# A change to a kernel

A Trainium2 kernel in raw Bass. Each change is traced through the code before it is run; then its result is given, and at the end why.

## The inputs

From the reference program:

~~~python
kernel_name = 'mk_cond_resid_d1_seqx_r2_45fdf4'
_drawn_inputs = setup_inputs
def setup_inputs(seed: int=0):
    np.random.seed(seed)
    _w = jnp.asarray
    def _rec_inputs():
        import jax
        import jax.numpy as jnp
        _rk = jax.random.key(seed)
        x = -0.000125 + 0.9999 * jax.random.normal(jax.random.fold_in(_rk, 1), (32, 512, 512), jnp.float32)
        _lenS = 512 - jax.random.randint(jax.random.fold_in(_rk, 7), (32,), 0, max(1, 512 // 4) + 1, jnp.int32)
        _lenS2 = 512 - jax.random.randint(jax.random.fold_in(_rk, 8), (32,), 0, max(1, 512 // 4) + 1, jnp.int32)
        cond_1024 = -0.00493535 + 1.00056 * jax.random.normal(jax.random.fold_in(_rk, 11), (32, 512), jnp.float32)
        return (x, cond_1024)
    x, cond_1024 = _rec_inputs()
    def _L0_cond_setup():
        import jax, jax.numpy as jnp
        import numpy as np
        import math
        N, T, D, H = (64, 256, 512, 512)
        key = jax.random.key(seed)
        k1, k2, k3, k4 = jax.random.split(key, 4)
        x = jax.random.normal(k1, (N, T, D), dtype=jnp.float32)
        h0 = jax.random.normal(k2, (N, H), dtype=jnp.float32)
        Wx = jax.random.normal(k3, (D, 4 * H), dtype=jnp.float32) / math.sqrt(D)
        Wh = jax.random.normal(k4, (H, 4 * H), dtype=jnp.float32) / math.sqrt(H)
        b = jnp.zeros((4 * H,), dtype=jnp.float32)
        return {'x': x, 'h0': h0, 'Wx': Wx, 'Wh': Wh, 'b': b}
    _L0_cond_all = _L0_cond_setup()
    _L0_cond_in = {k: v for k, v in _L0_cond_all.items() if k in ('Wx', 'Wh', 'b')}
    del _L0_cond_all
    return {'x': x, 'cond_1024': cond_1024, 'L0_cond_Wx': _L0_cond_in['Wx'], 'L0_cond_Wh': _L0_cond_in['Wh'], 'L0_cond_b': _L0_cond_in['b']}
def setup_inputs(seed=0):
    import zlib
    import numpy as np
    out = dict(_drawn_inputs(seed))
    spreads = {'L0_cond_b': (0.0, 0.1)}
    factors = {}
    for name, (base, spread) in spreads.items():
        noise = np.random.default_rng([zlib.crc32(name.encode()), seed]).standard_normal(out[name].shape)
        drawn = base * np.exp(spread * noise) if base else spread * noise
        out[name] = jnp.asarray(drawn.astype(out[name].dtype))
    for name, factor in factors.items():
        out[name] = (out[name] * factor).astype(out[name].dtype)
    return out
~~~

## The kernel

This version passes the check below.

~~~python
from contextlib import ExitStack
import concourse.bass as bass
from concourse import mybir
ALU = mybir.AluOpType
ACT = mybir.ActivationFunctionType
F32 = mybir.dt.float32
F16 = mybir.dt.float16
P = 128
GATES = 4
WSCALE = 64.0
CHUNK = 8
GROUP = 4
SLOTS = 4
BODY = 4
PLAIN = 16
PAIR0, GROUP0 = PLAIN // 2, PLAIN // GROUP
P_A11, P_S1, P_S2, P_A12, P_S3, P_S4, P_A22 = range(7)
W_B11, W_B12, W_B21, W_B22 = P_A11, 7, P_A12, P_S4
EARLY, LATE = slice(0, 3), slice(3, 7)
W_PLACE = {W_B11: (0, 0), W_B12: (0, 1), W_B21: (2, 0), W_B22: (2, 1),
           P_S3: (2, 1), P_S1: (0, 1), P_S2: (0, 0), P_A22: (2, 0)}
FORMED = tuple((n, k) for n in (P_S3, P_S1, P_S2, P_A22) for k in range(2))
FORM_AT = (0, 1, 2, 2, 3, 4, 5, 6)
CAST_AT = (3, 4, 5, 6, 7, 8, 9, 10)
REST_AT = (6, 7, 8, 9, 10, 11, 12, 14)
BIAS_AT = 13
HALVED = (0, 6, 7)
A11, S1, S2, A21, A12, S3, S4, A22 = range(8)
F_EARLY, F_LATE = slice(0, 3), slice(4, 8)
def lstm_residual(nc, x, h0, w_x, w_h, bias, out):
    N, T, D = x.shape
    H = h0.shape[1]
    J = D // P
    assert D == H and J * N == P and w_x.shape[1] == GATES * H
    G = GATES * P
    HALF = G // 2
    B = P // 2
    RING = CHUNK * SLOTS
    CHUNKS = T // CHUNK
    assert T % CHUNK == 0 and CHUNK == 2 * GROUP and CHUNKS > SLOTS and GROUP == 4 and BODY == 4
    X_DMA = 16 * J
    UNSCALE = 1.0 / WSCALE
    x_v = [x[:, :, j * P:(j + 1) * P] for j in range(J)]
    out_v = [out[:, :, j * P:(j + 1) * P] for j in range(J)]
    w_v = [w.rearrange("(p k) c -> k p c", k=J)[k] for w in (w_x, w_h) for k in range(J)]
    with ExitStack() as ctx:
        def sb(name, shape, dt):
            return ctx.enter_context(nc.sbuf_tensor(name, shape, dt))
        def psum(name, shape, dt):
            return ctx.enter_context(nc.psum_tensor(name, shape, dt))
        def sem(name):
            return ctx.enter_context(nc.semaphore(name))
        xw_hi = sb("xw_hi", [P, 8, 2, J, HALF], F16)
        xw_lo = sb("xw_lo", [P, 8, 2, J, HALF], F16)
        hw_hi = sb("hw_hi", [P, J, J, G], F16)
        hw_lo = sb("hw_lo", [P, J, J, G], F16)
        w_raw = sb("w_raw", [P, 2 * J, GATES * H], F32)
        bias_rows = sb("bias_rows", [P, G], F32)
        spread = sb("spread", [P, P], F32)
        bias_scaled = sb("bias_scaled", [P, G], F32)
        bias_diff = sb("bias_diff", [P, HALF], F32)
        zeros = sb("zeros", [P, G], F16)
        x_ring = sb("x_ring", [P, RING * P], F32)
        h0_raw = sb("h0_raw", [P, P], F32)
        x_now = sb("x_now", [P, GROUP * P], F32)
        x_blocks = sb("x_blocks", [P, 2, 2, 8, B], F32)
        xT_hi = sb("xT_hi", [P, 2, 7, B], F16)
        xT_lo = sb("xT_lo", [P, 2, 7, B], F16)
        xp_hi = sb("xp_hi", [P, GROUP, J, N], F16)
        xp_lo = sb("xp_lo", [P, GROUP, J, N], F16)
        h_hi = sb("h_hi", [P, P], F16)
        h_lo = sb("h_lo", [P, P], F16)
        h_full = sb("h_full", [P, GROUP, P], F32)
        hT_hi = sb("hT_hi", [P, P], F16)
        hT_lo = sb("hT_lo", [P, P], F16)
        i_f = sb("i_f", [P, 2 * P], F32)
        g_gate = sb("g_gate", [P, P], F32)
        s1t1 = sb("s1t1", [P, HALF], F32)
        o_gate = sb("o_gate", [P, P], F32)
        c_state = sb("c_state", [P, P], F32)
        i_g = sb("i_g", [P, P], F32)
        f_c = sb("f_c", [P, P], F32)
        tanh_c = sb("tanh_c", [P, P], F32)
        even = [psum(f"even{p}", [P, G], F32) for p in range(2)]
        odd = [psum(f"odd{p}", [P, G], F32) for p in range(2)]
        s1t1_sum = psum("s1t1_sum", [P, G], F32)
        plain_even = psum("plain_even", [P, G], F32)
        plain_odd = psum("plain_odd", [P, G], F32)
        IF, OG = slice(0, HALF), slice(HALF, G)
        w_loaded = [sem(f"w_loaded{n}") for n in range(2 * J)]
        w_half_loaded = {n: sem(f"w_half_loaded{n}") for n in HALVED}
        bias_cleared = sem("bias_cleared")
        spread_zeroed = sem("spread_zeroed")
        spread_ready = sem("spread_ready")
        bias_spread = sem("bias_spread")
        bias_ready = sem("bias_ready")
        bias_loaded = sem("bias_loaded")
        h0_loaded = sem("h0_loaded")
        x_first_loaded = sem("x_first_loaded")
        x_loaded = sem("x_loaded")
        out_stored = sem("out_stored")
        w_diff_ready = sem("w_diff_ready")
        xw_hi_ready = [sem(f"xw_hi_ready{n}") for n in range(8)]
        xw_lo_ready = [sem(f"xw_lo_ready{n}") for n in range(8)]
        hw_hi_ready = sem("hw_hi_ready")
        hw_lo_ready = sem("hw_lo_ready")
        bias_diff_ready = sem("bias_diff_ready")
        zeros_ready = sem("zeros_ready")
        banks_open = sem("banks_open")
        c_zeroed = sem("c_zeroed")
        x_now_ready = sem("x_now_ready")
        x_blocks_ready = sem("x_blocks_ready")
        xp_hi_ready = sem("xp_hi_ready")
        xp_ready = sem("xp_ready")
        plain_seeded = sem("plain_seeded")
        early_hi_ready = sem("early_hi_ready")
        early_ready = sem("early_ready")
        late_hi_ready = sem("late_hi_ready")
        late_ready = sem("late_ready")
        a11_done = sem("a11_done")
        s1_done = sem("s1_done")
        s2_done = sem("s2_done")
        s3_done = sem("s3_done")
        a22_done = sem("a22_done")
        seeded = sem("seeded")
        if_even_ready = sem("if_even_ready")
        s1t1_seeded = sem("s1t1_seeded")
        s1t1_ready = sem("s1t1_ready")
        og_even_ready = sem("og_even_ready")
        og_odd_ready = sem("og_odd_ready")
        gates_ready = sem("gates_ready")
        if_ready = [sem(f"if_ready{two}") for two in range(2)]
        g_ready = [sem(f"g_ready{two}") for two in range(2)]
        i_g_ready = [sem(f"i_g_ready{two}") for two in range(2)]
        c_ready = [sem(f"c_ready{two}") for two in range(2)]
        tanh_c_ready = [sem(f"tanh_c_ready{two}") for two in range(2)]
        h_hi_ready = [sem(f"h_hi_ready{two}") for two in range(2)]
        hT_hi_ready = [sem(f"hT_hi_ready{two}") for two in range(2)]
        o_ready = sem("o_ready")
        h_full_ready = sem("h_full_ready")
        h_lo_ready = sem("h_lo_ready")
        hT_lo_ready = sem("hT_lo_ready")
        out_ready = sem("out_ready")
        block = ctx.enter_context(nc.Block())
        def steps(engine, step, body=CHUNK, begin=0):
            with nc.Fori(begin, T // body - 1, engines=(engine,), hint_back_edge=True) as c:
                for s in range(body):
                    step(c * body + s, s, body, c)
            for s in range(body):
                step(T - body + s, s, body - 1 - s, T // body - 1)
        def blocks_count(group, n):
            if isinstance(group, int) and group < GROUP0:
                return group * 2 + min(n, 2)
            return group * 6 + (n - 4 * GROUP0)
        def half_of(a, two):
            return a.rearrange("p (e k) -> p e k", k=J)[:, :, 2 * two:2 * two + 2]
        def ring_of(group):
            return bass.ds(group % (RING // GROUP) * (GROUP * P), GROUP * P)
        def in_ring(j, slot, first=0, count=CHUNK):
            rows = x_ring[j * N:(j + 1) * N, bass.ds(slot * (CHUNK * P) + first * P, count * P)]
            return rows.rearrange("n (t f) -> n t f", f=P)
        def load_first(engine, j):
            engine.dma_start(in_ring(j, 0, 0, GROUP), x_v[j][:, 0:GROUP, :]).then_inc(x_first_loaded, 16)
        def half_columns(gates):
            return slice(gates * HALF * J, (gates + 1) * HALF * J)
        @block.sync
        def _(sp):
            def load_x(slot, t0):
                for j in range(J):
                    sp.dma_start(in_ring(j, slot), x_v[j][:, bass.ds(t0, CHUNK), :]).then_inc(x_loaded, 16)
            def store(slot, t0, first=0, count=CHUNK):
                for j in range(J):
                    sp.dma_start(out_v[j][:, bass.ds(t0 + first, count), :],
                                 in_ring(j, slot, first, count)).then_inc(out_stored, 16)
            def chunk(c, loads=True):
                slot, t_out, t_in = c % SLOTS, c * CHUNK, (c + SLOTS) * CHUNK
                if not isinstance(c, int):
                    slot, t_out, t_in = sp.snap(slot), sp.snap(t_out), sp.snap(t_in)
                sp.wait_ge(out_ready, c * CHUNK + CHUNK)
                store(slot, t_out)
                if loads:
                    sp.wait_ge(x_loaded, (c + SLOTS) * X_DMA)
                    sp.wait_ge(out_stored, c * X_DMA + X_DMA)
                    load_x(slot, t_in)
            for j in range(J // 2):
                load_first(sp, j)
            for n in range(2 * J):
                if n in HALVED:
                    for gates, done in enumerate((w_half_loaded[n], w_loaded[n])):
                        cols = half_columns(gates)
                        sp.dma_start(w_raw[:, n, cols], w_v[n][:, cols]).then_inc(done, 16)
                else:
                    sp.dma_start(w_raw[:, n, :], w_v[n]).then_inc(w_loaded[n], 16)
            for j in range(J):
                sp.dma_start(in_ring(j, 0, GROUP, GROUP), x_v[j][:, GROUP:CHUNK, :]).then_inc(x_loaded, 16)
            for c in range(1, SLOTS):
                sp.wait_ge(x_loaded, c * X_DMA)
                load_x(c, c * CHUNK)
            with sp.Fori(0, CHUNKS - SLOTS) as c:
                chunk(c)
            for c in range(CHUNKS - SLOTS, CHUNKS - 1):
                chunk(c, loads=False)
            slot = (CHUNKS - 1) % SLOTS
            sp.wait_ge(out_ready, T - GROUP)
            store(slot, T - CHUNK, 0, GROUP)
            sp.wait_ge(out_ready, T - 1)
            store(slot, T - CHUNK, GROUP, GROUP - 1)
            sp.wait_ge(out_ready, T)
            sp.dma_start(out[:, T - 1, :].rearrange("n (j f) -> j n f", j=J),
                         x_ring[:, ((slot + 1) * CHUNK - 1) * P:(slot + 1) * CHUNK * P]).then_inc(out_stored, 16)
            sp.wait_ge(out_stored, (CHUNKS + 1) * X_DMA + 16)
        @block.tensor
        def _(pe):
            def product(bank, n, pair, cols=IF, first=0, last=6):
                for g in range(first, last):
                    part, k = divmod(g, 2)
                    x_part, w_part = ((xT_hi, xw_hi), (xT_hi, xw_lo), (xT_lo, xw_hi))[part]
                    for j in range(J):
                        mm = nc.tensor.matmul(bank[j * N:(j + 1) * N, cols], x_part[:, pair, n, k * N:(k + 1) * N],
                                              w_part[:, n, k, j, :], start=False, stop=False, skip_group_check=True)
                return mm
            def recur_add(bank, hT, w, k):
                for j in range(J):
                    mm = nc.tensor.matmul(bank[j * N:(j + 1) * N, :], hT[:, k * N:(k + 1) * N], w[:, k, j, :],
                                          start=False, stop=False, skip_group_check=True)
                return mm
            def plain_bank(s):
                return plain_odd if s % 2 else plain_even
            def plain_add(bank, part, halves, w, slot, k):
                first, last = ((W_B11, W_B12), (W_B21, W_B22))[k // 2]
                blocks = slice(first, last + 1, last - first) if len(halves) == 2 else (first, last)[halves[0]]
                cols = slice(halves[0] * HALF, (halves[-1] + 1) * HALF)
                for j in range(J):
                    nc.tensor.matmul(bank[j * N:(j + 1) * N, cols], part[:, slot, k, :], w[:, blocks, k % 2, j, :],
                                     start=False, stop=False, skip_group_check=True)
            def plain(t):
                if t == 1:
                    pe.wait_ge(bias_ready, 1)
                else:
                    pe.wait_ge(plain_seeded, t - 1)
                pe.wait_ge(xp_ready, t + 1)
                for part, w in ((xp_hi, xw_hi), (xp_hi, xw_lo), (xp_lo, xw_hi)):
                    for k in range(J):
                        plain_add(plain_bank(t), part, (0, 1), w, t % GROUP, k)
            def plain_recur(t):
                pe.wait_ge(hT_hi_ready[0], t + 1)
                for w in (hw_hi, hw_lo):
                    for k in range(J):
                        recur_add(plain_bank(t), hT_hi, w, k)
                pe.wait_ge(hT_lo_ready, t + 1)
                for k in range(J):
                    mm = recur_add(plain_bank(t), hT_lo, hw_hi, k)
                mm.then_inc(gates_ready, 1)
            def keep_going():
                for _ in range(3):
                    for j in range(J):
                        nc.tensor.matmul(s1t1_sum[j * N:(j + 1) * N, :], zeros[:, 0:N], zeros[:, :],
                                         start=True, stop=True)
            def first_step():
                bank = plain_even
                pe.wait_ge(xp_ready, 1)
                for k in range(J):
                    for half in range(2):
                        n = ((W_B11, W_B12), (W_B21, W_B22))[k // 2][half]
                        pe.wait_ge(xw_hi_ready[n], k % 2 + 1)
                        plain_add(bank, xp_hi, (half,), xw_hi, 0, k)
                        plain_add(bank, xp_lo, (half,), xw_hi, 0, k)
                        pe.wait_ge(xw_lo_ready[n], k % 2 + 1)
                        plain_add(bank, xp_hi, (half,), xw_lo, 0, k)
                    keep_going()
                pe.wait_ge(hT_lo_ready, 1)
                for k in range(J):
                    pe.wait_ge(hw_hi_ready, (k + 1) * GATES)
                    recur_add(bank, hT_hi, hw_hi, k)
                    recur_add(bank, hT_lo, hw_hi, k)
                    if k == J - 1:
                        keep_going()
                    pe.wait_ge(hw_lo_ready, k + 1)
                    mm = recur_add(bank, hT_hi, hw_lo, k)
                    if k < J - 1:
                        keep_going()
                mm.then_inc(gates_ready, 1)
            def recur(t, s):
                now, since = t + 1, t + (1 - PLAIN)
                if not isinstance(t, int):
                    now, since = pe.snap(now), pe.snap(since)
                bank = (odd if s % 2 else even)[s // 2 % 2]
                for two, count in enumerate((now, since)):
                    pe.wait_ge(hT_hi_ready[two], count)
                    for k in range(2 * two, 2 * two + 2):
                        for w in (hw_hi, hw_lo):
                            recur_add(bank, hT_hi, w, k)
                pe.wait_ge(hT_lo_ready, now)
                for k in range(J):
                    mm = recur_add(bank, hT_lo, hw_hi, k)
                mm.then_inc(gates_ready, 1)
            def open_pair(q, p):
                pe.wait_ge(seeded, q + (1 - PAIR0))
                pe.wait_ge(early_ready, q + (1 - PAIR0))
                product(odd[p], P_A11, p).then_inc(a11_done, 1)
            def middle(q, p):
                if isinstance(q, int) and q == PAIR0:
                    pe.wait_ge(xw_lo_ready[P_S1], 2)
                    pe.wait_ge(xw_lo_ready[P_S2], 2)
                pe.wait_ge(s1t1_seeded, q + (1 - PAIR0))
                pe.wait_ge(late_ready, q + (1 - PAIR0))
                product(s1t1_sum, P_S1, p).then_inc(s1_done, 1)
                pe.wait_ge(if_even_ready, q + (1 - PAIR0))
                product(even[p], P_A12, p, last=3)
                product(odd[p], P_S2, p).then_inc(s2_done, 1)
            def close_even(q, p):
                if isinstance(q, int) and q == PAIR0:
                    pe.wait_ge(xw_lo_ready[P_S3], 2)
                pe.wait_ge(og_even_ready, q + (1 - PAIR0))
                product(odd[p], P_S3, p).then_inc(s3_done, 1)
                product(even[p], P_A12, p, first=3)
                product(even[p], P_S4, p, cols=OG)
            def close_odd(q, p):
                pe.wait_ge(og_odd_ready, q + (1 - PAIR0))
                product(odd[p], P_A22, p).then_inc(a22_done, 1)
            def step(t, s, left, c, plain_steps=0):
                q, p = c * (BODY // 2) + s // 2, s // 2 % 2
                if plain_steps <= 0:
                    recur(t, s)
                elif t == 0:
                    first_step()
                else:
                    plain_recur(t)
                if plain_steps > 1:
                    plain(t + 1)
                if s % 2 == 0:
                    if left >= 3 and plain_steps <= 2:
                        middle(q + 1, 1 - p)
                    if plain_steps <= 0:
                        close_odd(q, p)
                else:
                    if left >= 2 and plain_steps <= 1:
                        close_even(q + 1, 1 - p)
                    if left >= 4 and plain_steps <= 3:
                        open_pair(q + 2, p)
            pe.wait_ge(zeros_ready, 1)
            for bank in (plain_even, plain_odd, *even, *odd):
                mm = nc.tensor.matmul(bank[:, :], zeros[:, 0:P], zeros[:, :], start=True, stop=True)
            mm.then_inc(banks_open, 1)
            pe.wait_ge(spread_ready, J)
            pe.wait_ge(bias_loaded, 16)
            for bank in (plain_even, plain_odd):
                for j in range(J):
                    mm = nc.tensor.matmul(bank[j * N:(j + 1) * N, :], spread[:, j * N:(j + 1) * N], bias_rows[:, :],
                                          start=False, stop=False, skip_group_check=True)
            mm.then_inc(bias_spread, 1)
            for t in range(PLAIN):
                step(t, t % BODY, BODY, t // BODY, PLAIN - t)
            pe.wait_ge(xw_lo_ready[P_A22], 2)
            steps(mybir.EngineType.PE, step, BODY, begin=PLAIN // BODY)
        @block.scalar
        def _(act):
            def seed(p):
                nc.scalar.activation(odd[p][:, IF], bias_scaled[:, IF], ACT.Copy).then_inc(seeded, 1)
            def seed_s1t1(q):
                if isinstance(q, int) and q == PAIR0:
                    act.wait_ge(bias_diff_ready, 1)
                else:
                    act.wait_ge(s1t1_ready, q - PAIR0)
                nc.scalar.activation(s1t1_sum[:, IF], bias_diff[:, :], ACT.Copy).then_inc(s1t1_seeded, 1)
            def take_s1t1(q):
                act.wait_ge(s1_done, q + (1 - PAIR0))
                if not isinstance(q, int) or q > PAIR0:
                    act.wait_ge(og_odd_ready, q - PAIR0)
                nc.scalar.activation(s1t1[:, :], s1t1_sum[:, IF], ACT.Copy).then_inc(s1t1_ready, 1)
            def seed_plain(t):
                nc.scalar.activation((plain_odd if t % 2 else plain_even)[:, :], bias_scaled[:, :],
                                     ACT.Copy).then_inc(plain_seeded, 1)
            def copy_even(q, p):
                act.wait_ge(a11_done, q + (1 - PAIR0))
                nc.scalar.activation(even[p][:, IF], odd[p][:, IF], ACT.Copy).then_inc(if_even_ready, 1)
            def copy_x(group):
                nc.scalar.activation(x_now[:, :], x_ring[:, ring_of(group)], ACT.Copy).then_inc(x_now_ready, 1)
            def cast_plain(t):
                act.wait_ge(x_blocks_ready, blocks_count(t // GROUP, 2))
                first = (A11, A21)[t % 2]
                nc.scalar.activation(xp_hi[:, t % GROUP, :, :].rearrange("p (h k) e -> p h (k e)", h=2),
                                     x_blocks[:, t // GROUP % 2, t // 2 % 2, first:first + 5:4, :],
                                     ACT.Copy).then_inc(xp_hi_ready, 1)
            def cast_early(group, pair):
                act.wait_ge(x_blocks_ready, blocks_count(group, 5))
                nc.scalar.activation(xT_hi[:, pair % 2, EARLY, :], x_blocks[:, pair // 2 % 2, pair % 2, F_EARLY, :],
                                     ACT.Copy).then_inc(early_hi_ready, 1)
            def cast_late(group, pair):
                act.wait_ge(x_blocks_ready, blocks_count(group, 6))
                nc.scalar.activation(xT_hi[:, pair % 2, LATE, :], x_blocks[:, pair // 2 % 2, pair % 2, F_LATE, :],
                                     ACT.Copy).then_inc(late_hi_ready, 1)
            def step(t, s, left, c):
                q, r = c * (CHUNK // 2) + s // 2, s // 2
                plain_steps = PLAIN - t if isinstance(t, int) else 0
                now, since = t + 1, t + (1 - PLAIN)
                if not isinstance(t, int):
                    now, since = act.snap(now), act.snap(since)
                act.wait_ge(gates_ready, now)
                if plain_steps > 0:
                    bank = plain_odd if s % 2 else plain_even
                    nc.scalar.activation(i_f[:, :], bank[:, IF], ACT.Sigmoid, scale=UNSCALE).then_inc(if_ready[0], 1)
                    nc.scalar.activation(g_gate[:, :], bank[:, 3 * P:4 * P], ACT.Tanh,
                                         scale=UNSCALE).then_inc(g_ready[0], 1)
                else:
                    bank = (odd if s % 2 else even)[r % 2]
                    for two in range(2):
                        i_f_half, bank_half = [a.rearrange("p (g e k) -> p g e k", g=2, k=J)[:, :, :, 2 * two:2 * two + 2]
                                               for a in (i_f[:, :], bank[:, IF])]
                        nc.scalar.activation(i_f_half, bank_half, ACT.Sigmoid,
                                             scale=UNSCALE).then_inc(if_ready[two], 1)
                        nc.scalar.activation(half_of(g_gate[:, :], two), half_of(bank[:, 3 * P:4 * P], two), ACT.Tanh,
                                             scale=UNSCALE).then_inc(g_ready[two], 1)
                nc.scalar.activation(o_gate[:, :], bank[:, 2 * P:3 * P], ACT.Sigmoid,
                                     scale=UNSCALE).then_inc(o_ready, 1)
                if s % 2 and left >= 4 and plain_steps <= 3:
                    if plain_steps <= 0:
                        act.wait_ge(if_ready[1], since)
                    seed(r % 2)
                if plain_steps > 0:
                    act.wait_ge(c_ready[0], now)
                    nc.scalar.activation(tanh_c[:, :], c_state[:, :], ACT.Tanh).then_inc(tanh_c_ready[0], 1)
                else:
                    for two, count in enumerate((now, since)):
                        act.wait_ge(c_ready[two], count)
                        nc.scalar.activation(half_of(tanh_c[:, :], two), half_of(c_state[:, :], two),
                                             ACT.Tanh).then_inc(tanh_c_ready[two], 1)
                if plain_steps > 2:
                    act.wait_ge(o_ready, t + 1)
                    seed_plain(t + 2)
                if s % 2 == 0 and left >= 3 and plain_steps <= 2:
                    take_s1t1(q + 1)
                if plain_steps > GROUP:
                    cast_plain(t + GROUP)
                if s % 2:
                    if left >= 4 and plain_steps <= 3:
                        copy_even(q + 2, r % 2)
                    if left >= 6 and plain_steps <= 5:
                        cast_early(c * 2 + (s + 5) // GROUP, r + 3)
                    if left >= 4 and plain_steps <= 3:
                        seed_s1t1(q + 2)
                if s % GROUP == 0 and left >= CHUNK:
                    if s == 0:
                        act.wait_ge(x_loaded, (c + 2) * X_DMA)
                    act.wait_ge(x_blocks_ready, blocks_count(c * 2 + s // GROUP + 1, 6))
                    copy_x(c * 2 + s // GROUP + 2)
                if s % 2 == 0 and left >= 5 and plain_steps <= 4:
                    if plain_steps <= 0:
                        act.wait_ge(a22_done, q + (1 - PAIR0))
                    cast_late(c * 2 + (s + 4) // GROUP, r + 2)
                for piece, (n, k) in enumerate(FORMED):
                    if plain_steps > 0 and CAST_AT[piece] == t:
                        act.wait_ge(w_diff_ready, piece + 1)
                        split_x_hi(n, *W_PLACE[n], k)
            def split_hi(src, dst):
                return nc.scalar.activation(dst, src, ACT.Copy, scale=WSCALE)
            def split_x_hi(n, k0, gates, k):
                split_hi(w_raw[:, k0 + k, half_columns(gates)].rearrange("p (g j f) -> p g j f", g=2, j=J),
                         xw_hi[:, n, k, :, :].rearrange("p j (g f) -> p g j f", g=2)).then_inc(xw_hi_ready[n], 1)
            def split_h_hi(k):
                src = w_raw[:, J + k, :].rearrange("p (g j f) -> p g j f", g=GATES, j=J)
                dst = hw_hi[:, k, :, :].rearrange("p j (g f) -> p g j f", g=GATES)
                for g in range(GATES):
                    if J + k in HALVED and g < GATES // 2:
                        act.wait_ge(w_half_loaded[J + k], 16)
                    else:
                        act.wait_ge(w_loaded[J + k], 16)
                    split_hi(src[:, g, :, :], dst[:, g, :, :]).then_inc(hw_hi_ready, 1)
            for j in range(J // 2, J):
                load_first(act, j)
            act.wait_ge(bias_cleared, 1)
            act.dma_start(bias_rows[::N, :].rearrange("j (g f) -> j g f", g=GATES),
                          bias.rearrange("(g j f) -> j g f", g=GATES, j=J)).then_inc(bias_loaded, 16)
            act.dma_start(h0_raw[:, :], h0.rearrange("n (j f) -> j n f", j=J)).then_inc(h0_loaded, 16)
            act.preload_act_table_set("sigmoid_and_others")
            act.wait_ge(x_first_loaded, X_DMA)
            copy_x(0)
            for k in range(J):
                for n in ((W_B11, W_B12), (W_B21, W_B22))[k // 2]:
                    act.wait_ge(w_half_loaded[0] if n == W_B11 and k == 0 else w_loaded[k], 16)
                    split_x_hi(n, *W_PLACE[n], k % 2)
                    if n == W_B11 and k < 2:
                        cast_plain(k)
                if k == 0:
                    act.wait_ge(bias_spread, 1)
                    nc.scalar.activation(bias_scaled[:, :], plain_odd[:, :], ACT.Copy).then_inc(bias_ready, 1)
                if k == 2:
                    cast_plain(2)
                    cast_plain(3)
            for k in range(J):
                split_h_hi(k)
            act.wait_ge(x_loaded, X_DMA)
            act.wait_ge(x_blocks_ready, 2)
            copy_x(1)
            for t in range(PLAIN):
                step(t, t % CHUNK, CHUNK, t // CHUNK)
            steps(mybir.EngineType.Activation, step, begin=PLAIN // CHUNK)
        @block.vector
        def _(dve):
            def transpose_h(ready, part, to, done, count, first=0, tiles=J):
                dve.wait_ge(ready, count)
                k = slice(first, first + tiles)
                nc.vector.transpose(to[:, :].rearrange("p (k e) -> p k e", k=J)[:, k, :],
                                    part[:, :].rearrange("p (e k) -> p k e", k=J)[:, k, :]).then_inc(done, 1)
            def transpose_x(group, g, odd):
                dve.wait_ge(x_now_ready, group + 1)
                src = x_now[:, :].rearrange("p (q s e k) -> p q s k e", q=2, s=2, k=J)
                first = (A11, A21)[odd]
                dst = x_blocks[:, g % 2, :, first:first + 5:4, :]
                nc.vector.transpose(dst, src[:, :, odd, :, :]).then_inc(x_blocks_ready, 1)
            def combine(group, g, to, a, b, op, after):
                blocks = x_blocks[:, g % 2, :, :, :]
                dve.wait_ge(x_blocks_ready, blocks_count(group, after))
                nc.vector.tensor_tensor(blocks[:, :, to, :], blocks[:, :, a, :], blocks[:, :, b, :],
                                        op).then_inc(x_blocks_ready, 1)
            def rest_plain(t):
                dve.wait_ge(xp_hi_ready, t + 1)
                first = (A11, A21)[t % 2]
                lo, hi = [a[:, t % GROUP, :, :].rearrange("p (h k) e -> p h (k e)", h=2) for a in (xp_lo, xp_hi)]
                nc.vector.tensor_tensor(lo, x_blocks[:, t // GROUP % 2, t // 2 % 2, first:first + 5:4, :], hi,
                                        ALU.subtract).then_inc(xp_ready, 1)
            def rest_early(q, pair):
                dve.wait_ge(early_hi_ready, q + (1 - PAIR0))
                nc.vector.tensor_tensor(xT_lo[:, pair % 2, EARLY, :], x_blocks[:, pair // 2 % 2, pair % 2, F_EARLY, :],
                                        xT_hi[:, pair % 2, EARLY, :], ALU.subtract).then_inc(early_ready, 1)
            def rest_late(q, pair):
                dve.wait_ge(late_hi_ready, q + (1 - PAIR0))
                nc.vector.tensor_tensor(xT_lo[:, pair % 2, LATE, :], x_blocks[:, pair // 2 % 2, pair % 2, F_LATE, :],
                                        xT_hi[:, pair % 2, LATE, :], ALU.subtract).then_inc(late_ready, 1)
            def fill_og_even(q, p):
                dve.wait_ge(s2_done, q + (1 - PAIR0))
                dve.wait_ge(s1t1_ready, q + (1 - PAIR0))
                nc.vector.tensor_tensor(even[p][:, OG], odd[p][:, IF], s1t1[:, :], ALU.add).then_inc(og_even_ready, 1)
            def fill_og_odd(q, p):
                dve.wait_ge(s3_done, q + (1 - PAIR0))
                nc.vector.tensor_tensor(odd[p][:, OG], odd[p][:, IF], s1t1[:, :], ALU.add).then_inc(og_odd_ready, 1)
            def add_out(group, first, count):
                ring = x_ring[:, bass.ds(group % (RING // GROUP) * (GROUP * P) + first * P, count * P)]
                nc.vector.tensor_tensor(ring, ring, h_full[:, first:first + count, :].rearrange("p r f -> p (r f)"),
                                        ALU.add).then_inc(out_ready, count)
            def forget(two, count):
                dve.wait_ge(if_ready[two], count)
                nc.vector.tensor_tensor(half_of(f_c[:, :], two), half_of(i_f[:, P:2 * P], two),
                                        half_of(c_state[:, :], two), ALU.mult)
            def remember(two, count):
                dve.wait_ge(g_ready[two], count)
                nc.vector.tensor_tensor(half_of(i_g[:, :], two), half_of(i_f[:, 0:P], two), half_of(g_gate[:, :], two),
                                        ALU.mult).then_inc(i_g_ready[two], 1)
            def take_in(two, count):
                dve.wait_ge(i_g_ready[two], count)
                nc.vector.tensor_tensor(half_of(c_state[:, :], two), half_of(i_g[:, :], two), half_of(f_c[:, :], two),
                                        ALU.add).then_inc(c_ready[two], 1)
            def step(t, s, left, c):
                q, r, group = c * (CHUNK // 2) + s // 2, s // 2, c * 2 + s // GROUP
                now, since = t + 1, t + (1 - PLAIN)
                if not isinstance(t, int):
                    now, since = dve.snap(now), dve.snap(since)
                h_now = h_full[:, s % GROUP, :]
                plain_steps = PLAIN - t if isinstance(t, int) else 0
                if plain_steps > 0:
                    dve.wait_ge(if_ready[0], now)
                    nc.vector.tensor_tensor(f_c[:, :], i_f[:, P:2 * P], c_state[:, :], ALU.mult)
                    dve.wait_ge(g_ready[0], now)
                    nc.vector.tensor_tensor(i_g[:, :], i_f[:, 0:P], g_gate[:, :], ALU.mult).then_inc(i_g_ready[0], 1)
                    dve.wait_ge(i_g_ready[0], now)
                    nc.vector.tensor_tensor(c_state[:, :], i_g[:, :], f_c[:, :], ALU.add).then_inc(c_ready[0], 1)
                else:
                    forget(0, now)
                    remember(0, now)
                    forget(1, since)
                    take_in(0, now)
                    remember(1, since)
                    take_in(1, since)
                if plain_steps > 1:
                    dve.wait_ge(tanh_c_ready[0], now)
                    nc.vector.tensor_tensor(h_hi[:, :], o_gate[:, :], tanh_c[:, :], ALU.mult).then_inc(h_hi_ready[0], 1)
                    transpose_h(h_hi_ready[0], h_hi, hT_hi, hT_hi_ready[0], t + 2)
                else:
                    for two, count in enumerate((now, since)):
                        if two == 0 or plain_steps <= 0:
                            dve.wait_ge(tanh_c_ready[two], count)
                        if left:
                            nc.vector.tensor_tensor(half_of(h_hi[:, :], two), half_of(o_gate[:, :], two),
                                                    half_of(tanh_c[:, :], two), ALU.mult).then_inc(h_hi_ready[two], 1)
                            transpose_h(h_hi_ready[two], h_hi, hT_hi, hT_hi_ready[two], (t + 2, t + (2 - PLAIN))[two],
                                        2 * two, 2)
                nc.vector.tensor_tensor(h_now, o_gate[:, :], tanh_c[:, :], ALU.mult).then_inc(h_full_ready, 1)
                dve.wait_ge(h_full_ready, now)
                if left:
                    nc.vector.tensor_tensor(h_lo[:, :], h_now, h_hi[:, :], ALU.subtract).then_inc(h_lo_ready, 1)
                    transpose_h(h_lo_ready, h_lo, hT_lo, hT_lo_ready, t + 2)
                if s % 2 == 0:
                    if left >= 3 and plain_steps <= 2:
                        fill_og_even(q + 1, (r + 1) % 2)
                    if left >= 5 and plain_steps <= 4:
                        rest_late(q + 2, r + 2)
                else:
                    if left >= 2 and plain_steps <= 1:
                        fill_og_odd(q + 1, (r + 1) % 2)
                    if left >= 6 and plain_steps <= 5:
                        rest_early(q + 3, r + 3)
                if plain_steps == PLAIN:
                    rest_plain(2)
                    rest_plain(3)
                    dve.wait_ge(xp_ready, GROUP)
                if plain_steps > GROUP:
                    rest_plain(t + GROUP)
                if left >= CHUNK:
                    ahead, g = group + 2, s // GROUP
                    whole = not isinstance(ahead, int) or ahead >= GROUP0
                    if s % GROUP == 0:
                        transpose_x(ahead, g, 0)
                    if s % GROUP == 1:
                        transpose_x(ahead, g, 1)
                    if s % GROUP == 1 and whole:
                        combine(ahead, g, S1, A21, A22, ALU.add, 2)
                    if s % GROUP == 2 and whole:
                        combine(ahead, g, S3, A11, A21, ALU.subtract, 2)
                        combine(ahead, g, S2, S1, A11, ALU.subtract, 3)
                    if s % GROUP == 3 and whole:
                        combine(ahead, g, S4, A12, S2, ALU.subtract, 5)
                if left == 1:
                    add_out(group, 0, GROUP - 1)
                elif left == 0:
                    add_out(group, GROUP - 1, 1)
                elif s % GROUP == GROUP - 1:
                    add_out(group, 0, GROUP)
                if plain_steps > 0 and t == BIAS_AT:
                    form_bias()
                for piece, (n, k) in enumerate(FORMED):
                    if plain_steps > 0 and FORM_AT[piece] == t:
                        form(n, k)
                    if plain_steps > 0 and REST_AT[piece] == t:
                        split_x_lo(n, *W_PLACE[n], k)
            def form_bias():
                dve.wait_ge(bias_ready, 1)
                nc.vector.tensor_tensor(bias_diff[:, :], bias_scaled[:, HALF:G], bias_scaled[:, 0:HALF],
                                        ALU.subtract).then_inc(bias_diff_ready, 1)
            def form(n, k):
                k0, gates = W_PLACE[n]
                place = raw(k0 + k, gates)
                a, b, op, was, formed = {P_S3: (place, raw(k, 1), ALU.subtract, W_B22, 0),
                                         P_S1: (place, raw(k, 0), ALU.subtract, W_B12, k + 1),
                                         P_S2: (raw(2 + k, 1), place, ALU.add, W_B11, 2 + k + 1),
                                         P_A22: (place, raw(k, 0), ALU.subtract, W_B21, 4 + k + 1)}[n]
                dve.wait_ge(xw_hi_ready[was], k + 1)
                dve.wait_ge(xw_lo_ready[was], k + 1)
                if formed:
                    dve.wait_ge(w_diff_ready, formed)
                nc.vector.tensor_tensor(place, a, b, op).then_inc(w_diff_ready, 1)
            def split_lo(src, hi, lo):
                return nc.vector.scalar_tensor_tensor(out=lo, in0=src, scalar=WSCALE, in1=hi,
                                                      op0=ALU.mult, op1=ALU.subtract)
            def split_x_lo(n, k0, gates, k):
                dve.wait_ge(xw_hi_ready[n], k + 1)
                src = w_raw[:, k0 + k, :].rearrange("p (g j f) -> p g j f", g=GATES, j=J)
                hi = xw_hi[:, n, k, :, :].rearrange("p j (g f) -> p g j f", g=2)
                lo = xw_lo[:, n, k, :, :].rearrange("p j (g f) -> p g j f", g=2)
                for g in range(2):
                    v = split_lo(src[:, 2 * gates + g, :, :], hi[:, g, :, :], lo[:, g, :, :])
                v.then_inc(xw_lo_ready[n], 1)
            def split_h_lo(k):
                src = w_raw[:, J + k, :].rearrange("p (g j f) -> p g j f", g=GATES, j=J)
                hi = hw_hi[:, k, :, :].rearrange("p j (g f) -> p g j f", g=GATES)
                lo = hw_lo[:, k, :, :].rearrange("p j (g f) -> p g j f", g=GATES)
                for g in range(GATES):
                    dve.wait_ge(hw_hi_ready, k * GATES + g + 1)
                    v = split_lo(src[:, g, :, :], hi[:, g, :, :], lo[:, g, :, :])
                v.then_inc(hw_lo_ready, 1)
            def raw(k, gates):
                return w_raw[:, k, gates * HALF * J:(gates + 1) * HALF * J]
            nc.vector.memset(zeros[:, :], 0.0).then_inc(zeros_ready, 1)
            nc.vector.memset(bias_rows[:, :], 0.0).then_inc(bias_cleared, 1)
            nc.vector.memset(spread[:, :], 0.0).then_inc(spread_zeroed, 1)
            nc.vector.memset(c_state[:, :], 0.0).then_inc(c_zeroed, 1)
            dve.wait_ge(spread_zeroed, 1)
            for j in range(J):
                nc.vector.memset(spread[j * N:j * N + 1, j * N:(j + 1) * N], WSCALE).then_inc(spread_ready, 1)
            transpose_x(0, 0, 0)
            transpose_x(0, 0, 1)
            for k in range(J):
                for n in ((W_B11, W_B12), (W_B21, W_B22))[k // 2]:
                    split_x_lo(n, *W_PLACE[n], k % 2)
                    if n == W_B11 and k < 2:
                        rest_plain(k)
            dve.wait_ge(h0_loaded, 16)
            nc.vector.tensor_copy(h_hi[:, :], h0_raw[:, :]).then_inc(h_hi_ready[0], 1)
            transpose_h(h_hi_ready[0], h_hi, hT_hi, hT_hi_ready[0], 1)
            nc.vector.tensor_tensor(h_lo[:, :], h0_raw[:, :], h_hi[:, :], ALU.subtract).then_inc(h_lo_ready, 1)
            transpose_h(h_lo_ready, h_lo, hT_lo, hT_lo_ready, 1)
            for k in range(J):
                split_h_lo(k)
            transpose_x(1, 1, 0)
            transpose_x(1, 1, 1)
            dve.wait_ge(c_zeroed, 1)
            for t in range(PLAIN):
                step(t, t % CHUNK, CHUNK, t // CHUNK)
            steps(mybir.EngineType.DVE, step, begin=PLAIN // CHUNK)
_INS = ['x', 'cond_1024', 'L0_cond_Wx', 'L0_cond_Wh', 'L0_cond_b']
def kernel(**inputs):
    import numpy as _np
    import concourse.bacc as _bacc
    from concourse import mybir as _mybir
    from concourse.bass_utils import run_bass_kernel_spmd as _run
    nc = _bacc.Bacc("TRN2", target_bir_lowering=False, num_devices=1)
    arrays, args = {}, []
    for name in _INS:
        a = _np.ascontiguousarray(inputs[name])
        arrays[f"in_{name}_dram"] = a
        args.append(nc.dram_tensor(f"in_{name}_dram", a.shape, _mybir.dt.from_np(a.dtype), kind="ExternalInput").ap())
    o = nc.dram_tensor("out_0_dram", inputs['x'].shape, _mybir.dt.float32, kind="ExternalOutput").ap()
    lstm_residual(nc, *args, o)
    r = _run(nc, [arrays], core_ids=[0])
    return r.results[0]["out_0_dram"]
~~~

## The check

Each version is built for the chip and then run in the instruction-level simulator with its race detector on. The run must end, and the outputs must be finite and agree with the reference within bounds. A version can fail by a data race, a semaphore race, a deadlock, NaN or inf, wrong values, a read of memory that it has not written, or a refusal by the build. The simulator fills memory that was never written with NaN and refuses most reads of bytes that still belong to an earlier tile.

## Change 1, to the kernel above

~~~diff
--- before.py
+++ after.py
@@ -20,11 +20,11 @@
 W_PLACE = {W_B11: (0, 0), W_B12: (0, 1), W_B21: (2, 0), W_B22: (2, 1),
            P_S3: (2, 1), P_S1: (0, 1), P_S2: (0, 0), P_A22: (2, 0)}
 FORMED = tuple((n, k) for n in (P_S3, P_S1, P_S2, P_A22) for k in range(2))
-FORM_AT = (0, 1, 2, 2, 3, 4, 5, 6)
+FORM_AT = (0, 1, 2, 3, 4, 5, 6, 6)
 CAST_AT = (3, 4, 5, 6, 7, 8, 9, 10)
-REST_AT = (6, 7, 8, 9, 10, 11, 12, 14)
-BIAS_AT = 13
-HALVED = (0, 6, 7)
+REST_AT = (7, 8, 9, 10, 11, 12, 13, 14)
+BIAS_AT = 7
+HALVED = (0, 7)
 A11, S1, S2, A21, A12, S3, S4, A22 = range(8)
 F_EARLY, F_LATE = slice(0, 3), slice(4, 8)
 def lstm_residual(nc, x, h0, w_x, w_h, bias, out):
@@ -62,6 +62,8 @@
         zeros = sb("zeros", [P, G], F16)
         x_ring = sb("x_ring", [P, RING * P], F32)
         h0_raw = sb("h0_raw", [P, P], F32)
+        h0_last = sb("h0_last", [P, N], F32)
+        h0T_last = sb("h0T_last", [P, N], F32)
         x_now = sb("x_now", [P, GROUP * P], F32)
         x_blocks = sb("x_blocks", [P, 2, 2, 8, B], F32)
         xT_hi = sb("xT_hi", [P, 2, 7, B], F16)
@@ -96,6 +98,8 @@
         bias_ready = sem("bias_ready")
         bias_loaded = sem("bias_loaded")
         h0_loaded = sem("h0_loaded")
+        h0_last_ready = sem("h0_last_ready")
+        h0T_last_ready = sem("h0T_last_ready")
         x_first_loaded = sem("x_first_loaded")
         x_loaded = sem("x_loaded")
         out_stored = sem("out_stored")
@@ -244,12 +248,17 @@
                         plain_add(plain_bank(t), part, (0, 1), w, t % GROUP, k)
             def plain_recur(t):
                 pe.wait_ge(hT_hi_ready[0], t + 1)
-                for w in (hw_hi, hw_lo):
-                    for k in range(J):
-                        recur_add(plain_bank(t), hT_hi, w, k)
+                if t == 1:
+                    pe.wait_ge(hw_hi_ready, J * GATES)
+                for k in range(J):
+                    recur_add(plain_bank(t), hT_hi, hw_hi, k)
                 pe.wait_ge(hT_lo_ready, t + 1)
                 for k in range(J):
-                    mm = recur_add(plain_bank(t), hT_lo, hw_hi, k)
+                    recur_add(plain_bank(t), hT_lo, hw_hi, k)
+                if t == 1:
+                    pe.wait_ge(hw_lo_ready, J)
+                for k in range(J):
+                    mm = recur_add(plain_bank(t), hT_hi, hw_lo, k)
                 mm.then_inc(gates_ready, 1)
             def keep_going():
                 for _ in range(3):
@@ -269,16 +278,21 @@
                         plain_add(bank, xp_hi, (half,), xw_lo, 0, k)
                     keep_going()
                 pe.wait_ge(hT_lo_ready, 1)
-                for k in range(J):
+                for k in range(J - 1):
                     pe.wait_ge(hw_hi_ready, (k + 1) * GATES)
                     recur_add(bank, hT_hi, hw_hi, k)
                     recur_add(bank, hT_lo, hw_hi, k)
-                    if k == J - 1:
-                        keep_going()
                     pe.wait_ge(hw_lo_ready, k + 1)
-                    mm = recur_add(bank, hT_hi, hw_lo, k)
-                    if k < J - 1:
-                        keep_going()
+                    recur_add(bank, hT_hi, hw_lo, k)
+                    keep_going()
+                pe.wait_ge(h0T_last_ready, 1)
+                last = w_raw[:, 2 * J - 1, :].rearrange("p (g j f) -> p j g f", g=GATES, j=J)
+                for half, loaded in enumerate((w_half_loaded[2 * J - 1], w_loaded[2 * J - 1])):
+                    pe.wait_ge(loaded, 16)
+                    for j in range(J):
+                        mm = nc.tensor.matmul(bank[j * N:(j + 1) * N, half * HALF:(half + 1) * HALF], h0T_last[:, :],
+                                              last[:, j, 2 * half:2 * half + 2, :],
+                                              start=False, stop=False, skip_group_check=True)
                 mm.then_inc(gates_ready, 1)
             def recur(t, s):
                 now, since = t + 1, t + (1 - PLAIN)
@@ -439,7 +453,13 @@
                         cast_early(c * 2 + (s + 5) // GROUP, r + 3)
                     if left >= 4 and plain_steps <= 3:
                         seed_s1t1(q + 2)
-                if s % GROUP == 0 and left >= CHUNK:
+                if plain_steps == PLAIN:
+                    act.wait_ge(x_loaded, X_DMA)
+                    act.wait_ge(x_blocks_ready, 2)
+                    copy_x(1)
+                    act.wait_ge(x_blocks_ready, 4)
+                    copy_x(2)
+                elif s % GROUP == 0 and left >= CHUNK:
                     if s == 0:
                         act.wait_ge(x_loaded, (c + 2) * X_DMA)
                     act.wait_ge(x_blocks_ready, blocks_count(c * 2 + s // GROUP + 1, 6))
@@ -489,9 +509,6 @@
                     cast_plain(3)
             for k in range(J):
                 split_h_hi(k)
-            act.wait_ge(x_loaded, X_DMA)
-            act.wait_ge(x_blocks_ready, 2)
-            copy_x(1)
             for t in range(PLAIN):
                 step(t, t % CHUNK, CHUNK, t // CHUNK)
             steps(mybir.EngineType.Activation, step, begin=PLAIN // CHUNK)
~~~

### Trace

1. Hunks in order.
 - Constants: FORM_AT, REST_AT, BIAS_AT and HALVED change. They touch `w_raw`, `w_diff_ready`, `xw_lo_ready` and the dictionary `w_half_loaded`, now with keys 0 and 7.
 - Two SBUF tensors are added, `h0_last` and `h0T_last`, each [128, 32] F32.
 - Two semaphores are added, `h0_last_ready` and `h0T_last_ready`.
 - `plain_recur`: the hw_lo products go last, and t == 1 gets waits on `hw_hi_ready` 16 and `hw_lo_ready` 4.
 - `first_step`: the loop covers k = 0..2, and k = 3 becomes fp32 matmuls of `h0T_last` with `w_raw[:, 7]`, after waits on `h0T_last_ready`, `w_half_loaded[7]` and `w_loaded[7]`.
 - ACT `step`: at t = 0 it runs `copy_x(1)` and `copy_x(2)` with waits on `x_loaded` 64 and `x_blocks_ready` 2, then 4.
 - ACT prologue: the old `copy_x(1)` and its two waits are removed.

2. Space. Large SBUF tensors: xw pair 65536, hw pair 32768, `w_raw` 65536, in all 163840 bytes per partition. The rest before the change: bias_rows 2048, spread 512, bias_scaled 2048, bias_diff 1024, zeros 1024, x_ring 16384, h0_raw 512, x_now 2048, x_blocks 8192, xT pair 3584, xp pair 2048, h pair 512, h_full 2048, hT pair 512, i_f 1024, g_gate 512, s1t1 1024, and five [P, P] F32 tensors 2560. That is 47616, total 211456. Adding 2 × 128 gives 211712. The Trainium skill's SBUF page puts the usable size at about 208 KiB, which is 212992. It fits, with about 1,200 bytes left.

3. HALVED = (0, 7). Does any line still ask for `w_half_loaded[6]`? `split_h_hi(2)` tests `J + k in HALVED`, 6 is absent, so it waits `w_loaded[6]`. The SP loop loads n = 6 whole with `w_loaded[6]` + 16. `w_half_loaded[2 * J - 1]` is key 7, which exists. Closed.

4. Schedule tables. Pieces 0..7 are formed at t = 0,1,2,3,4,5,6,6, cast at 3..10, rested at 7..14. P_S1 k=0 (piece 2) needs `w_diff_ready` 1, P_S2 k=1 needs 4, and P_A22 k=0 and k=1 need 5 and 6; all come earlier in DVE order. Each cast waits `piece + 1`. Piece 7 is formed in step 6 and cast in step 10. `BIAS_AT` 7 needs only `bias_ready`, and `seed_s1t1(PAIR0)` waits `bias_diff_ready`. The last rest, at t = 14, feeds the PE wait `xw_lo_ready[P_A22], 2` after the plain steps. In the loop, `form` must not overwrite `w_raw` while it is still read: its places are x weights k = 0..3, and row 7 is not among them. Closed.

5. Legality of the new matmuls. Stationary `h0T_last[:, :]` is 128 × 32 F32, moving `last[:, j, 2*half:2*half+2, :]` is 128 × 2 × 128 F32, output 32 partitions × 256 columns of one bank. Both operands are F32, as in the bias product of `spread` and `bias_rows`. Output partitions start at 0, 32, 64, 96. No illegal operand is visible.

6. Who writes `h0T_last`, and who raises `h0T_last_ready`? The name occurs in three kinds of lines after the change: the `sb(...)` declaration, the `sem(...)` declaration, and in `first_step` the lines `pe.wait_ge(h0T_last_ready, 1)` and the matmul operand. The VectorE block has no hunk. Its h0 lines remain `tensor_copy(h_hi, h0_raw)`, `transpose_h(...)` into `hT_hi`, the `h_lo` subtraction and `transpose_h(...)` into `hT_lo`. None has `.then_inc(h0T_last_ready, ...)`. The ACT and SP blocks have none either. `h0_last` and `h0_last_ready` are likewise never used. The semaphore stays at 0 and the wait for 1 can never be met.

7. Does PE reach that wait? `zeros_ready` comes from the first memset, `spread_ready` 4 and `bias_loaded` 16 follow. `xp_ready` 1 comes from `rest_plain(0)`. `hT_lo_ready` 1 comes from the h0 transposes. The loop k = 0..2 needs `hw_hi_ready` 4, 8, 12 and `hw_lo_ready` 1, 2, 3, all raised by ACT and DVE prologue code that waits on nothing from the first gates. PE therefore arrives and parks before the first `gates_ready` increment.

8. What happens elsewhere. ACT step 0 waits `gates_ready` 1, never raised. DVE finishes `split_h_lo` for k = 0..3, then runs `transpose_x(1, 1, 0)`, which waits `x_now_ready` 2. That increment is now in ACT step 0, behind the gates wait. SP waits `out_ready` 8. All four queues are stopped.

9. Is the moved copy a fault of its own? Suppose PE did release `gates_ready`. ACT step 0 would then run the three gate activations and meet `act.wait_ge(c_ready[0], 1)`. The `c_ready[0]` increment is in DVE step 0, after `transpose_x(1, 1, 0)` in program order. That transpose waits `x_now_ready` 2, and `copy_x(1)` follows the `c_ready[0]` wait on ACT. ACT waits for DVE and DVE for ACT. This is a second, independent cycle, certain too.

10. Could a race come sooner? Before the park, the prologue work on `w_raw`, `xw_*` and `hw_*` keeps its waits: each hi split follows its load semaphore, each lo split follows `xw_hi_ready` or `hw_hi_ready`. Removing `copy_x(1)` takes accesses away from this phase. `h0T_last` is never read, because its wait precedes the read, so no NaN or unwritten read is met. `plain_recur(1)` is not reached; its added waits 16 and 4 equal J × GATES and J, which the prologue raises. Nothing precedes the block.

11. Weighing. The first fault is the PE wait on `h0T_last_ready`, with no increment anywhere, met on every schedule in `first_step`. The second is the `c_ready[0]` / `x_now_ready` cycle at t = 0. Both are hangs. The forecast is that the run does not end.

Verdict before the run: it deadlocks (chance of passing: 1 in 100).

### Result

The version deadlocked.

~~~text
DeadlockException: Deadlock detected!
simulate(): machine quiescent with 13 timeline(s) still parked — deadlock:
  The program has branches, so an instruction said to be still to come may never run.
  Core 0: PE is stuck at I-461 (EventSemaphore, just before kernel.py:293): h0T_last_ready (Sem118) is 0 and must be >= 1. Nothing found on this core adds to it.
  Core 0: PL is stuck at I-4795 (EventSemaphore): barrier_Pool_Activation_PE_DVE_SP_gather (Sem96) is 0 and must be >= 4. SP I-4792 (Drain, just after kernel.py:213) would add 1, but comes 42 instructions after I-4798, where SP is stuck; 3 more instructions would add to it.
  Core 0: SP
~~~

## Trying a fix

Step 6 found this fault: I-461 is the PE wait just before kernel.py:293, where `h0T_last_ready` (Sem118) is 0, must be >= 1 and nothing adds to it. The message is cut after Core 0: SP. The repair must fill both h0 tensors, scaled by WSCALE, and mend step 9's cycle, `cast_plain(4)` before `copy_x(1)`, and the too-low `x_loaded` count for `copy_x(2)`.

~~~diff
--- before.py
+++ after.py
@@ -445,4 +445,8 @@
                 if s % 2 == 0 and left >= 3 and plain_steps <= 2:
                     take_s1t1(q + 1)
+                if plain_steps == PLAIN:
+                    act.wait_ge(x_loaded, X_DMA)
+                    act.wait_ge(x_blocks_ready, 2)
+                    copy_x(1)
                 if plain_steps > GROUP:
                     cast_plain(t + GROUP)
@@ -454,11 +458,5 @@
                     if left >= 4 and plain_steps <= 3:
                         seed_s1t1(q + 2)
-                if plain_steps == PLAIN:
-                    act.wait_ge(x_loaded, X_DMA)
-                    act.wait_ge(x_blocks_ready, 2)
-                    copy_x(1)
-                    act.wait_ge(x_blocks_ready, 4)
-                    copy_x(2)
-                elif s % GROUP == 0 and left >= CHUNK:
+                if s % GROUP == 0 and left >= CHUNK:
                     if s == 0:
                         act.wait_ge(x_loaded, (c + 2) * X_DMA)
@@ -508,4 +506,7 @@
                     cast_plain(2)
                     cast_plain(3)
+            act.wait_ge(h0_loaded, 16)
+            split_hi(h0_raw[:, :].rearrange("p (e k) -> p k e", k=J)[:, J - 1, :],
+                     h0_last[:, :]).then_inc(h0_last_ready, 1)
             for k in range(J):
                 split_h_hi(k)
@@ -618,4 +619,6 @@
                         rest_early(q + 3, r + 3)
                 if plain_steps == PLAIN:
+                    transpose_x(1, 1, 0)
+                    transpose_x(1, 1, 1)
                     rest_plain(2)
                     rest_plain(3)
@@ -706,8 +709,8 @@
             nc.vector.tensor_tensor(h_lo[:, :], h0_raw[:, :], h_hi[:, :], ALU.subtract).then_inc(h_lo_ready, 1)
             transpose_h(h_lo_ready, h_lo, hT_lo, hT_lo_ready, 1)
+            dve.wait_ge(h0_last_ready, 1)
+            nc.vector.transpose(h0T_last[:, :], h0_last[:, :]).then_inc(h0T_last_ready, 1)
             for k in range(J):
                 split_h_lo(k)
-            transpose_x(1, 1, 0)
-            transpose_x(1, 1, 1)
             dve.wait_ge(c_zeroed, 1)
             for t in range(PLAIN):
~~~

ACT writes 64 times the last h0 block, DVE transposes it and raises `h0T_last_ready`. At t = 0 ACT copies group 1 before `cast_plain(4)`, and DVE transposes it after the h work, giving `x_blocks_ready` 4. Group 2 then waits for `x_loaded` 128. The total stays 211712 bytes. Left are the two-dimensional fp32 transpose, the strided fp32 product, and a hidden order among the semaphores; these risks look small. Chance of passing: 86 in 100.

The patched version passed the check.

The message puts I-461 just before kernel.py:293. By the hunk header of change 1 that line is the first matmul that reads `h0T_last`, and the wait itself is line 288. The run confirms that the five hunks together build, end and agree with the reference; none was tested alone, and the patched version was not run on a chip. The patch cures the fault, because DVE now transposes the last h0 block and raises `h0T_last_ready`, so `first_step` gets real h0 data. It gives up a small freedom: ACT's `split_h_hi` calls now follow the wait on `h0_loaded`. The scaling could instead sit on DVE, which already waits for that load.

## Why change 1 failed

The rule that decides the case is in the code: a wait for at least 1 needs an increment that some queue reaches. Before the change `first_step` took its k = 3 operands from `hT_hi`, `hT_lo` and the hw pair, each with a producer and an increment in the printed code.

The faults behind it rest on two rules. Queues that wait for each other in a circle never move. The old prologue place of `copy_x(1)` put it ahead of every wait of ACT step 0, so DVE's transposes could finish before DVE step 0.

In this kernel a read of loaded data also needs the count of the load that brings it. Group 2 is the first half of chunk 1, and its load ends at `x_loaded` 128, the count that the old line `act.wait_ge(x_loaded, (c + 2) * X_DMA)` asked for at c = 0. A wait for 64 covers chunk 0 alone.

A chip would hang too. The code supplies no increment, and the Trainium skill's page on debugging hangs lists unsatisfiable semaphore waits as a cause.

The trace in hindsight. The forecast was right, and step 6 decided it. Step 2's total recounts to 211712 bytes with about 1,200 left. Step 9's second cycle is real by the code but was not reached. The patched version does not have it, since DVE raises `c_ready[0]` before `transpose_x(1, 1, 0)` there. The trace missed two things in ACT step 0: the wait of `cast_plain(4)` ahead of `copy_x(1)`, and `copy_x(2)` behind an `x_loaded` count that covers chunk 0 only. The patched version is free of both. Its build and pass support the space sum of step 2 and the legality of the fp32 matmuls in step 5, as far as the check goes.

To carry over. When a change adds a semaphore and a consumer, find its increment before anything else. When it moves a copy from a prologue into a step, check every earlier wait in that step against work that needs the copy, and check that each copy still waits for the load count of its own data.
